# A change to a kernel

A Trainium2 kernel in raw Bass. Each change is traced through the code before it is run; then its result is given, and at the end why.

## The kernel

This version passes the check below. Parts that the changes do not touch are left out, as marked.

~~~python
import concourse.bass as bass
from concourse import mybir
from contextlib import ExitStack
from itertools import count
def gnn_two_layers(nc, A, out):
    fp32, bf16, i32 = mybir.dt.float32, mybir.dt.bfloat16, mybir.dt.int32
    ALU, ACT, AX = mybir.AluOpType, mybir.ActivationFunctionType, mybir.AxisListType
    P = 128
    N, D = A["x"].shape
    E = A["src"].shape[0]
    TY = A["L1_gnn_edge_emb"].shape[0]
    WIN = P - TY
    NT = -(-N // WIN)
    LAST = N - (NT - 1) * WIN
    GN = 4
    NG = NT // GN
# ... lines 17 to 20 left out
    BLK = 32
    FLD = 5
    NB = ER * ROW // BLK
    SG = 4
    RB = P // BLK
    SLOTS = (E + NT * (BLK - 1 + P - 1)) // P
    NGR = -(-SLOTS // SG)
    SLOTS = NGR * SG
    assert NGR % 2 == 1 and NGR % 3 == 2 and NGR <= P
    RC = -(-SLOTS * RB // P)
# ... lines 31 to 43 stand in the diff
        p, n = ap2.shape
        return ap2.rearrange("p (a n) -> p a n", a=1).to_broadcast([p, m, n])
    def bi(ap2, m):
        p, n = ap2.shape
        return ap2.rearrange("p (n a) -> p n a", a=1).to_broadcast([p, n, m])
    def prow(ap1, p):
        return ap1.rearrange("(a n) -> a n", a=1).to_broadcast([p, ap1.shape[0]])
    top = ExitStack()
    with top:
        def sbt(name, shape, dt, ctx=top):
            return ctx.enter_context(nc.sbuf_tensor(name, shape, dt))
        ps = top.enter_context(nc.psum_tensor("ps", [P, 8 * 512], fp32))
        x = sbt("x_sb", [WIN, NT * D], fp32)
        acc = sbt("acc", [P, (NT + 1) * 2 * P], fp32)
        ident = sbt("ident", [P, P], fp32)
        iof = sbt("iof", [P, P], fp32)
        pcol = sbt("pcol", [P, 1], fp32)
        srcs = sbt("srcs", [P, NGR * SG], i32)
        edgef = sbt("edgef", [P, NGR * 4 * SG], fp32)
# ... lines 63 to 73 left out
        rpart = halves[0:TY, 0:3 * D]
        ACW0 = 2 * WIN
        ACW1 = 2 * WIN + TY
        x3 = x[:, :].rearrange("p (t d) -> p t d", t=NT)
# ... lines 78 to 89 stand in the diff
            bpool = s("bpool", [WIN, D], fp32)
            bself = s("bself", [WIN, D], fp32)
# ... lines 92 to 120 left out
            wantf = s("wantf", [NGR, SG * RB], fp32)
            want_i = s("want_i", [NGR, SG * RB], i32)
# ... lines 123 to 130 stand in the diff
            flds3 = flds[0:NGR, :].rearrange("p (f e) -> p f e", f=FLD)
# ... lines 132 to 139 stand in the diff
            sd = s("sd", [WIN, GN], fp32)
            rs = s("rs", [WIN, GN], fp32)
# ... lines 142 to 150 left out
            late_in = sem("late1_in")
            vec_ready = sem("vec_ready")
            vec_taken = sem("vec_taken")
# ... lines 154 to 159 stand in the diff
            io_set = sem("io_set")
            id_set = sem("id_set")
# ... lines 162 to 172 left out
            nat_in = sem("nat_in")
            rows_ready = sem("rows_ready")
            rows_out = sem("rows_out")
# ... lines 176 to 200 left out
            def _(eng):
                eng.wait_ge(pads_set, 1)
                full = (ER - 1) * ROW
                for f, name, off in ((1, "dst", 0), (3, "dst", 1), (0, "src", 0), (2, "edge_type_16", 0)):
                    dst_cols = slice(f * ROW, (f + 1) * ROW)
                    eng.dma_start(nat_i[0:ER - 1, dst_cols],
                                  A[name][off:off + full].rearrange("(p e) -> p e", e=ROW)).then_inc(edges_in, 16)
                    eng.dma_start(nat_i[ER - 1:ER, f * ROW:f * ROW + EL - off],
                                  A[name][off + full:E].rearrange("(p e) -> p e", p=1)).then_inc(edges_in, 16)
# ... lines 210 to 215 stand in the diff
                eng.dma_start(bpool[:, :], prow(A["L0_gnn_b_pool"], WIN)).then_inc(bias_in, 16)
                eng.dma_start(bself[:, :], prow(A["L0_gnn_b_self"], WIN)).then_inc(bias_in, 16)
                eng.dma_start(bneigh[:, :], prow(A["L0_gnn_b_neigh"], WIN)).then_inc(bias_in, 16)
# ... lines 219 to 228 left out
                eng.dma_start(wins[:, :], win_d.rearrange("(a c) -> a c", a=1)).then_inc(want_in, 16)
                eng.wait_ge(recs_in, 16 * RC)
# ... lines 231 to 237 stand in the diff
                first = (SG * RB - 1) * FLD * BLK + last_dst
                with nc.allow_non_contiguous_dma(reason="one element of each group"):
# ... lines 240 to 249 stand in the diff
                eng.wait_ge(edges_in, 160)
                with nc.allow_non_contiguous_dma(reason="vectors of a few hundred elements as columns"):
                    for t, name in ((task, "L1_gnn_task_embedding"), (mab1, "L1_gnn_ma_b1"), (mab2, "L1_gnn_ma_b2"),
                                    (uab1, "L1_gnn_ua_b1"), (uab2, "L1_gnn_ua_b2"), (msgb, "L1_gnn_msg_b")):
                        eng.dma_start(t, A[name].rearrange("(k p) -> p k", p=P)).then_inc(params_in, 16)
# ... lines 255 to 281 left out
                def h0(i):
# ... lines 283 to 286 left out
                    for k in range(GN):
                        ins = eng.activation(h[:, k * D:(k + 1) * D], x[:, bass.ds((i * GN + k) * D, D)], ACT.Relu,
                                             scale=rs[:, k:k + 1], bias=nb[:, k:k + 1])
                    ins.then_inc(h_ready, 1)
                def turn(i):
                    eng.wait_ge(t_ready, i + 1)
                    src = bank(0, 2).rearrange("p (k c) -> p k c", k=GN)[:, :, 0:2 * WIN]
                    eng.activation(hT[:, :].rearrange("p (k c) -> p k c", k=GN), src, ACT.Copy).then_inc(hT_ready, 1)
# ... lines 295 to 309 left out
            def _(eng):
                eng.memset(ident[:, :], 0.0).then_inc(id_set, 1)
                eng.wait_ge(id_set, 1)
                eng.affine_select(out=ident[:, :], in_=ident[:, :], compare_op=ALU.not_equal, fill=1.0,
                                  base=0, pattern=[[-1, P]], channel_multiplier=1).then_inc(id_set, 1)
# ... lines 315 to 339 left out
            def _(eng):
# ... lines 341 to 388 left out
                for f in range(FLD):
                    for k in range(SG):
                        ins = eng.transpose(bank(f)[:, k * NGR:(k + 1) * NGR],
                                            flds[0:NGR, f * GW + k * P:f * GW + (k + 1) * P], ident[0:NGR, 0:NGR])
                    ins.then_inc(cols_ready, 1)
            @block.vector
# ... lines 395 to 400 stand in the diff
                eng.memset(ones[:, :], 1.0)
# ... lines 402 to 434 left out
                eng.scalar_tensor_tensor(out=blk4[:, :, 4, :], in0=be(same[:, :]), scalar=-2 * NPAD, in1=be(nat_f[:, 0:ROW]),
                                         op0=ALU.mult, op1=ALU.add).then_inc(blk_ready, 1)
                for w in range(1, NT + 1):
                    if w > 4:
# ... lines 439 to 445 stand in the diff
                eng.wait_ge(prep, next(step))
                eng.tensor_copy(s_i[:, :], s_f[:, :]).then_inc(starts_read, 1)
                eng.wait_ge(starts_read, 1)
                eng.tensor_scalar(fb_i[:, :], s_i[:, :], BLK.bit_length() - 1, None, ALU.arith_shift_right).then_inc(prep, 1)
# ... lines 450 to 527 left out
                w0b = bi(w0[:, :], P)
# ... lines 529 to 535 stand in the diff
                e4k = e4.rearrange("p (k e) -> p k e", k=SG)
# ... lines 537 to 543 stand in the diff
                    if f == 0:
                        eng.tensor_copy(srcs[:, :].rearrange("p (g k) -> p g k", k=SG), src)
# ... lines 546 to 551 stand in the diff
            if not isinstance(n, int) or n > 0:
                eng.wait_ge(sem, n)
        def over_groups(eng, step, ring, lag, ahead=0, back=4):
            first = -(-back // ring) * ring
            turns = (NGR - ahead - first) // ring
            for g in range(first):
                step(g, g % ring, g // ring)
            with eng.Fori(0, turns) as i:
                for r in range(ring):
# ... lines 561 to 575 stand in the diff
            regs = [eng.alloc_register(name=f"win{n}_{k}") for k in range(SG)]
            eng.load(regs, wins[0:1, bass.ds(g * SG, SG)])
# ... lines 578 to 607 stand in the diff
            ab1, emb, rsb, rres = (up[0:TY, a:a + D] for a in (1024, 1280, 1536, 1792))
            rres2 = up[0:TY, 2048:2304]
            upb1 = up[0:WIN, 2304:2560]
            params_in = sem2("params2_in")
            rows_in = sem2("rows_in")
            late_in = sem2("late_in")
            tps = sem2("tps")
            tv = sem2("tv")
# ... lines 616 to 668 stand in the diff
                for k in range(2):
                    ins = eng.transpose(bank(0)[:, k * TY:(k + 1) * TY], emb[:, k * P:(k + 1) * P], ident[0:TY, 0:TY])
# ... lines 671 to 692 left out
                eng.wait_ge(tv, T_MC)
                for k in range(2):
                    eng.matmul(bank(5)[0:TY, 0:D], embT[:, k * TY:(k + 1) * TY], mc[:, k * D:(k + 1) * D], start=k == 0, stop=False)
                for jh in range(2):
# ... lines 697 to 736 stand in the diff
                eng.tensor_scalar(gain[:, :], gain[:, :], 0.5, 1.0, ALU.mult, ALU.add).then_inc(done, 1)
                eng.wait_ge(done, next(one))
# ... lines 739 to 767 left out
                eng.wait_ge(done, next(one))
                eng.tensor_copy(rpart[:, 2 * D:3 * D], rres2).then_inc(done, 1)
                eng.wait_ge(tps, 4)
                eng.tensor_tensor(c2[:, :], bank(6)[0:WIN, 0:D], upb1, ALU.add)
# ... lines 772 to 801 stand in the diff
            step(0)
            with eng.Fori(0, NG - 1 - ahead) as i:
# ... lines 804 to 807 left out
        with b3:
            def s(name, shape, dt):
                return sbt(name, shape, dt, b3)
            def sem(name):
                return b3.enter_context(nc.semaphore(name))
# ... lines 813 to 825 left out
            zeros = s("zeros", [P, GN * ACW0], fp32)
            zeroed = sem("zeroed_b")
# ... lines 828 to 833 stand in the diff
            rs_ready = sem("rs_ready_b")
# ... lines 835 to 854 left out
            def _(eng):
                def step(i):
                    if has_tiles(i):
                        to = ph_d[bass.ds(i * (GN * WIN), GN * WIN), :].rearrange("(k p) d -> p k d", p=WIN)
                        eng.wait_ge(h_ready, i + 1)
                        eng.sem_inc(hop_s, 1)
                        eng.dma_start(to[:, :, D:2 * D], h[:, :].rearrange("p (k d) -> p k d", k=GN)).then_inc(h_stored, 16)
# ... lines 862 to 868 stand in the diff
            def _(eng):
# ... lines 870 to 898 left out
            def _(eng):
                def step(i):
                    if has_tiles(i):
# ... lines 902 to 906 left out
                        for k in range(GN):
                            ins = eng.activation(h[:, k * D:(k + 1) * D], x[:, bass.ds((i * GN + k) * D, D)], ACT.Relu,
                                                 scale=rs[:, k:k + 1], bias=nb[:, k:k + 1])
                        ins.then_inc(h_ready, 1)
                    if has_tiles(i - 1):
# ... lines 912 to 927 left out
                        eng.sem_inc(hop_a, 1)
                        eng.activation(up[0:WIN, bass.ds((i - 1) * (GN * D), GN * D)], bank(6, 2)[0:WIN, :], ACT.Copy).then_inc(u_out, 1)
                over_tiles(eng, step)
            @block.gpsimd
# ... lines 932 to 937 stand in the diff
                    eng.sem_inc(hop_p, 1)
                    eng.tensor_copy(nT[:, :], acc[:, bass.ds(i * (GN * ACW0), GN * ACW0)]).then_inc(nt_ready, 1)
                    eng.wait_ge(nt_ready, i + 1)
                    eng.sem_inc(hop_p, 1)
                    eng.tensor_copy(acc[:, bass.ds(i * (GN * ACW0), GN * ACW0)], zeros[:, :])
# ... lines 943 to 983 left out
        with b4:
            RING = 6
            def ring4(name, shape, dt, n=RING):
                return [sbt(f"{name}{r}", shape, dt, b4) for r in range(n)]
            def sem4(name):
                return b4.enter_context(nc.semaphore(name))
            gath = [attw] + ring4("gath1_", [P, SG * 2 * D], fp32, RING - 1)
            curi = ring4("curi1_", [P, SG], i32)
# ... lines 992 to 998 left out
            cur_ready = sem4("cur_ready1")
            got = [sem4(f"got1_{r}") for r in range(RING)]
# ... lines 1001 to 1017 left out
                def step(g, r, n):
                    wait(eng, hot_ready, g - 1)
                    key_r = key[r % 2]
                    eng.dma_start(key_r[0:WIN, :], prow(node_row_d[bass.ds(g * GW, GW)], WIN)).then_inc(key_in[r % 2], 16)
                    eng.dma_start(key_r[WIN:P, :], prow(type_row_d[bass.ds(g * GW, GW)], TY)).then_inc(key_in[r % 2], 16)
# ... lines 1023 to 1025 left out
                def step(g, r, n):
                    eng.wait_ge(cur_ready, g + 1)
                    wait(eng, sums_ready, g - 5)
                    eng.sem_inc(hop_p, 1)
                    for k in range(SG):
                        eng.indirect_dma_start(gath[r][:, k * 2 * D:(k + 1) * 2 * D], None, ph_d[:, :],
                                               bass.IndirectOffsetOnAxis(ap=curi[r][:, k:k + 1], axis=0)).then_inc(got[r], 16)
# ... lines 1033 to 1137 left out
        with b5:
            def s(name, shape, dt):
                return sbt(name, shape, dt, b5)
            def sem(name):
                return b5.enter_context(nc.semaphore(name))
# ... lines 1143 to 1217 left out
                def step(i):
                    if has_tiles(i + 1):
                        add_c2(i + 1)
                    eng.wait_ge(h1_in, i * 16 + 16)
                    hg = h1[:, :].rearrange("p (k d) -> p k d", k=GN)
                    eng.tensor_tensor(hg, hg, bc(upb2[:, :], GN), ALU.add).then_inc(hb_ready, 1)
                    xg = x3[:, bass.ds(i * GN, GN), :]
                    eng.tensor_tensor(xg, xg, bc(lnb[:, :], GN), ALU.add).then_inc(xb_ready, 1)
# ... lines 1226 to 1355 left out
def kernel(**inputs):
# ... lines 1357 to 1367 left out
    for i, (shape, dtype) in enumerate(_OUTS):
        dt = _mybir.dt.from_np(_np.dtype(dtype))
        outs.append(nc.dram_tensor(f"out_{i}_dram", shape, dt, kind="ExternalOutput").ap())
# ... lines 1371 to 1373 left out
~~~

## The check

Each version is built for the chip and then run in the instruction-level simulator with its race detector on. The run must end, and the outputs must be finite and agree with the reference within bounds. A version can fail by a data race, a semaphore race, a deadlock, NaN or inf, wrong values, a read of memory that it has not written, or a refusal by the build. The simulator fills memory that was never written with NaN and refuses most reads of bytes that still belong to an earlier tile.

## Change 1, to the kernel above

~~~diff
--- before.py
+++ after.py
@@ -31,13 +31,23 @@
     NPAD = 4000.0
     NEG = 3.0e38
     GW = SG * P
+    CH = -(-E // P)
+    CL = E - (P - 1) * CH
+    BJ = 8
+    NBJ = -(-CH // BJ)
+    HJ = 8
+    NHJ = -(-CH // HJ)
+    GJ = 4
+    NGJ = -(-CH // GJ)
+    assert 0 < CL <= CH
+    hist_d = nc.dram_tensor("hist_d", [P * CH + 1, D], fp32, kind="Internal").ap()
+    link_d = nc.dram_tensor("link_d", [P], fp32, kind="Internal").ap()
     blocks_d = nc.dram_tensor("blocks_d", [NB + 1, FLD * BLK], fp32, kind="Internal").ap()
     want_d = nc.dram_tensor("want_d", [RC * P], i32, kind="Internal").ap()
     rec_d = nc.dram_tensor("rec_d", [RC * P, FLD * BLK], fp32, kind="Internal").ap()
     win_d = nc.dram_tensor("win_d", [SLOTS], i32, kind="Internal").ap()
     node_row_d = nc.dram_tensor("node_row_d", [SLOTS * P], bf16, kind="Internal").ap()
     type_row_d = nc.dram_tensor("type_row_d", [SLOTS * P], bf16, kind="Internal").ap()
-    start_row_d = nc.dram_tensor("start_row_d", [SLOTS * P], bf16, kind="Internal").ap()
     hp_d = nc.dram_tensor("hp_d", [NT * WIN, D], fp32, kind="Internal").ap()
     ph_d = nc.dram_tensor("ph_d", [NT * WIN, 2 * D], fp32, kind="Internal").ap()
     def bc(ap2, m):
@@ -78,12 +88,27 @@
         edgef4 = edgef[:, :].rearrange("p (g f k) -> p g f k", g=NGR, f=4)
         def bank(b, n=1):
             return ps[:, b * 512:(b + n) * 512]
+        mc = sbt("mc", [P, 2 * D], fp32)
+        em = sbt("em", [TY, D], fp32)
+        c2 = sbt("c2", [WIN, D], fp32)
+        upw2 = sbt("upw2", [P, 2 * D], fp32)
+        w2b = sbt("w2b", [P, D], fp32)
+        b2c = sbt("b2c", [P, 1], fp32)
+        esc = sbt("esc", [P, 1], fp32)
+        chains = ExitStack()
+        chain_src = sbt("chain_src", [P, CH], i32, chains)
+        chain_dst = sbt("chain_dst", [P, CH], i32, chains)
+        chain_w = sbt("chain_w", [P, CH], fp32, chains)
+        chain_next = sbt("chain_next", [P, 1], i32, chains)
+        chain_prev = sbt("chain_prev", [P, 1], i32, chains)
+        first_sems = []
         b1 = ExitStack()
         with b1:
             def s(name, shape, dt):
                 return sbt(name, shape, dt, b1)
             def sem(name):
-                return b1.enter_context(nc.semaphore(name))
+                first_sems.append(nc.alloc_semaphore(name))
+                return first_sems[-1]
             wraw = s("wraw", [P, 3 * 2 * D], fp32)
             wpT = s("wpT", [P, 2 * D], fp32)
             wsT = s("wsT", [P, 2 * D], fp32)
@@ -123,8 +148,8 @@
             want_pad = s("want_pad", [1, RC * P - SLOTS * RB], i32)
             want = s("want", [P, RC], i32)
             recs = s("recs", [P, RC * FLD * BLK], fp32)
-            nat = s("nat", [NGR, SG * RB * FLD * BLK], fp32)
-            nat4 = nat[:, :].rearrange("p (b f e) -> p b f e", f=FLD, e=BLK)
+            nat = acc[0:NGR, 0:SG * RB * FLD * BLK]
+            nat4 = nat.rearrange("p (b f e) -> p b f e", f=FLD, e=BLK)
             prev = s("prev", [NGR, 1], fp32)
             dsts = s("dsts", [NGR, GW + 1], fp32)
             flds = s("flds", [P, FLD * GW], fp32)
@@ -132,8 +157,6 @@
             junk = flds[:, 0:4 * ROW]
             row_n = s("row_n", [NGR, GW], bf16)
             row_t = s("row_t", [NGR, GW], bf16)
-            row_s = s("row_s", [NGR, GW], bf16)
-            eqp = s("eqp", [NGR, GW], fp32)
             st = s("st", [WIN, GN * 6], fp32)
             mv = s("mv", [WIN, GN * 2], fp32)
             ve = s("ve", [WIN, GN], fp32)
@@ -154,6 +177,7 @@
             pads_set = sem("pads_set")
             x_pad = sem("x_pad")
             edges_in = sem("edges_in")
+            chain_in = sem("chain_in")
             x_in = sem("x_in")
             w_in = sem("w_in")
             bias_in = sem("bias_in")
@@ -210,6 +234,15 @@
                 w1 = A["edge_weight1"].rearrange("e o -> (e o)")
                 eng.dma_start(nat_w[0:ER - 1, :], w1[0:full].rearrange("(p e) -> p e", e=ROW)).then_inc(edges_in, 16)
                 eng.dma_start(nat_w[ER - 1:ER, 0:EL], w1[full:E].rearrange("(p e) -> p e", p=1)).then_inc(edges_in, 16)
+                most = (P - 1) * CH
+                for t, a in ((chain_src, A["src"]), (chain_dst, A["dst"]), (chain_w, w1)):
+                    eng.dma_start(t[0:P - 1, :], a[0:most].rearrange("(p e) -> p e", e=CH)).then_inc(chain_in, 16)
+                    eng.dma_start(t[P - 1:P, 0:CL], a[most:E].rearrange("(p e) -> p e", p=1)).then_inc(chain_in, 16)
+                rows_of = A["dst"][0:most].rearrange("(p e) -> p e", e=CH)
+                with nc.allow_non_contiguous_dma(reason="one element of each run"):
+                    eng.dma_start(chain_next[0:P - 2, :], rows_of[1:P - 1, 0:1]).then_inc(chain_in, 16)
+                    eng.dma_start(chain_next[P - 2:P - 1, :], A["dst"][most:most + 1].rearrange("(p e) -> p e", e=1)).then_inc(chain_in, 16)
+                    eng.dma_start(chain_prev[1:P, :], rows_of[:, CH - 1:CH]).then_inc(chain_in, 16)
                 for n, name in enumerate(("L0_gnn_W_pool", "L0_gnn_W_self", "L0_gnn_W_neigh")):
                     eng.dma_start(wraw[:, n * 2 * D:(n + 1) * 2 * D].rearrange("p (o i) -> p o i", o=2),
                                   A[name].rearrange("(o p) i -> p o i", p=P)).then_inc(w_in, 16)
@@ -231,7 +264,7 @@
                 eng.dma_start(rec_d.rearrange("(c p) f -> p c f", p=P),
                               recs[:, :].rearrange("p (c f) -> p c f", c=RC)).then_inc(recs_out, 16)
                 eng.wait_ge(recs_out, 16)
-                eng.dma_start(nat[:, :], rec_d[0:SLOTS * RB, :].rearrange("(g b) f -> g (b f)", g=NGR)).then_inc(nat_in, 16)
+                eng.dma_start(nat, rec_d[0:SLOTS * RB, :].rearrange("(g b) f -> g (b f)", g=NGR)).then_inc(nat_in, 16)
                 last_dst = 1 * BLK + BLK - 1
                 per = SG * RB * FLD * BLK
                 flat = rec_d.rearrange("r f -> (r f)")
@@ -240,10 +273,11 @@
                     eng.dma_start(prev[1:NGR, :],
                                   flat[0:(NGR - 1) * per].rearrange("(g c) -> g c", c=per)[:, first:first + 1])\
                        .then_inc(nat_in, 16)
-                eng.wait_ge(rows_ready, 3)
-                for d, t in ((node_row_d, row_n), (type_row_d, row_t), (start_row_d, row_s)):
+                eng.wait_ge(rows_ready, 2)
+                for d, t in ((node_row_d, row_n), (type_row_d, row_t)):
                     eng.dma_start(d.rearrange("(g e) -> g e", g=NGR), t[:, :]).then_inc(rows_out, 16)
-                eng.wait_ge(rows_out, 48)
+                eng.wait_ge(rows_out, 32)
+                eng.wait_ge(chain_in, 144)
             @block.scalar
             def _(eng):
                 eng.wait_ge(x_pad, 1)
@@ -395,6 +429,11 @@
             def _(eng):
                 eng.memset(nat_i[:, :].rearrange("p (f e) -> p f e", f=4)[:, 0:3:2, :], 0)
                 eng.memset(nat_i[:, :].rearrange("p (f e) -> p f e", f=4)[:, 1:4:2, :], int(NPAD))
+                eng.memset(chain_src[:, :], 0)
+                eng.memset(chain_dst[:, :], int(NPAD))
+                eng.memset(chain_w[:, :], 0.0)
+                eng.memset(chain_next[:, :], int(NPAD))
+                eng.memset(chain_prev[:, :], -1)
                 eng.memset(nat_w[:, :], 0.0).then_inc(pads_set, 1)
                 eng.memset(x[:, (NT - 1) * D:NT * D], 0.0).then_inc(x_pad, 1)
                 eng.memset(cnt[:, :], 0.0)
@@ -439,7 +478,6 @@
                         eng.wait_ge(cnt_ready, w - 4)
                     eng.tensor_scalar(junk[0:ER, w % 4 * ROW:(w % 4 + 1) * ROW], nat_f[:, 0:ROW], float(w * WIN), 0.0,
                                       ALU.is_lt, ALU.add, accum_out=cnt[:, w:w + 1]).then_inc(cnt_ready, 1)
-                eng.memset(acc[:, :], 0.0)
                 eng.wait_ge(starts_ready, 1)
                 eng.wait_ge(cnt_ready, NT)
                 eng.tensor_copy(s_f[:, :], bank(3)[0:NGR, 0:NT + 1]).then_inc(prep, 1)
@@ -529,7 +567,6 @@
                 eng.wait_ge(prep, next(step))
                 eng.tensor_tensor(flds3[:, 1, :].rearrange("p (k e) -> p k e", k=SG),
                                   dsts[:, 1:GW + 1].rearrange("p (k e) -> p k e", k=SG), w0b, ALU.subtract)
-                eng.tensor_tensor(eqp[:, :], dsts[:, 1:GW + 1], dsts[:, 0:GW], ALU.is_equal)
                 e4 = flds3[:, 4, :]
                 eng.tensor_copy(e4.rearrange("p (b e) -> p b e", e=BLK), nat4[:, :, 4, :]).then_inc(prep, 1)
                 eng.wait_ge(prep, next(step))
@@ -537,7 +574,6 @@
                 eng.tensor_tensor(e4k, e4k, w0b, ALU.subtract).then_inc(flds_ready, 1)
                 eng.tensor_copy(row_n[:, :], flds3[:, 1, :]).then_inc(rows_ready, 1)
                 eng.tensor_copy(row_t[:, :], flds3[:, 2, :]).then_inc(rows_ready, 1)
-                eng.tensor_scalar(row_s[:, :], eqp[:, :], -1.0, NEG, ALU.add, ALU.mult).then_inc(rows_ready, 1)
                 for f in range(FLD):
                     eng.wait_ge(cols_ready, f + 1)
                     src = bank(f)[:, 0:SG * NGR].rearrange("p (k g) -> p g k", k=SG)
@@ -546,6 +582,7 @@
                     else:
                         at = {3: 0, 4: 1, 2: 2, 1: 3}[f]
                         eng.tensor_copy(edgef4[:, :, at, :], src)
+        nc.clear_and_free_semaphores(first_sems)
         def has(g):
             return not isinstance(g, int) or 0 <= g < NGR
         def wait(eng, sem, n):
@@ -561,15 +598,6 @@
                     step(i * ring + (first + r), r, i + first // ring)
             for g in range(first + turns * ring, NGR + lag):
                 step(g, g % ring, g // ring)
-        qw = sbt("qw", [P, (NT + 1) * 3 * D], bf16)
-        qw3 = qw[:, :].rearrange("p (w c) -> p w c", w=NT + 1)
-        mc = sbt("mc", [P, 2 * D], fp32)
-        em = sbt("em", [TY, D], fp32)
-        c2 = sbt("c2", [WIN, D], fp32)
-        upw2 = sbt("upw2", [P, 2 * D], fp32)
-        w2b = sbt("w2b", [P, D], fp32)
-        b2c = sbt("b2c", [P, 1], fp32)
-        esc = sbt("esc", [P, 1], fp32)
         load_no = count()
         def windows(eng, g):
             n = next(load_no)
@@ -578,30 +606,70 @@
             return [eng.snap(r, donate=True, min_val=0, max_val=NT) for r in regs]
         b2 = ExitStack()
         with b2:
-            def s2(name, shape, dt):
-                return [sbt(f"{name}{r}", shape, dt, b2) for r in range(2)]
+            def s(name, shape, dt):
+                return sbt(name, shape, dt, b2)
+            def s2(name, shape, dt, n=2):
+                return [sbt(f"{name}{r}", shape, dt, b2) for r in range(n)]
             def sem2(name):
                 return b2.enter_context(nc.semaphore(name))
-            gath = s2("gath", [P, SG * D], fp32)
-            curi = s2("curi", [P, SG], i32)
-            gw = s2("gw", [P, SG * D], fp32)
-            mask = s2("mask", [P, GW], bf16)
-            scan = s2("scan", [P, 2 * GW], fp32)
-            rowm = s2("rowm", [P, SG * D], fp32)
-            ends = s2("ends", [P, SG * WIN], fp32)
-            cur_ready = sem2("cur_ready")
-            got = [sem2(f"got{r}") for r in range(2)]
-            mask_in = [sem2(f"mask_in{r}") for r in range(2)]
+            RINGG = 6
+            RINGH = 2
+            own = s("own", [P, CH], fp32)
+            low = s("low", [P, CH], fp32)
+            quo = s("quo", [P, CH], fp32)
+            tail = s("tail", [P, CH], fp32)
+            smask = s("smask", [P, CH], fp32)
+            node_b = s("node_b", [P, CH], bf16)
+            win_b = s("win_b", [P, CH], bf16)
+            place_i = s("place_i", [P, CH], i32)
+            part_i = s("part_i", [P, CH], i32)
+            off = s("off", [P, CH], fp32)
+            hi_b = s("hi_b", [P, CH], bf16)
+            lo_b = s("lo_b", [P, CH], bf16)
+            iob = s("iob", [P, P], bf16)
+            edge = s("edge", [P, 16], fp32)
+            gath = s2("gath", [P, GJ * D], fp32, RINGG)
+            hist = s2("hist", [P, HJ * D], fp32, RINGH)
+            first_state = s("first_state", [P, D], fp32)
+            zrow = s("zrow", [1, D], fp32)
+            node_hot = s2("node_hot", [P, BJ * WIN], bf16)
+            win_hot = s2("win_hot", [P, BJ * NT], bf16)
+            win_pos = s2("win_pos", [P, BJ * 2 * NT], bf16)
+            end_f = s("end_f", [WIN, NT], fp32)
+            end_z = s("end_z", [WIN, NT], fp32)
+            end_i = s("end_i", [WIN, NT], i32)
+            keep = s("keep", [WIN, NT], fp32)
+            tied_b = s("tied_b", [P, WIN], fp32)
+            tied_w = s("tied_w", [P, NT], fp32)
+            tied = s("tied", [P, NT * WIN], fp32)
+            link = s("link", [P, P], fp32)
+            run = s("run", [P, 2 * (P + 1)], fp32)
+            carry = s("carry", [P, D], fp32)
+            ngb = [gath[r][0:WIN, :] for r in range(2)]
+            prep2 = sem2("prep2")
+            io_set2 = sem2("io_set2")
+            got = [sem2(f"got{r}") for r in range(RINGG)]
             gw_ready = sem2("gw_ready")
+            stepped = sem2("stepped")
+            saved = [sem2(f"saved{r}") for r in range(RINGH)]
+            hot_made = sem2("hot_made")
+            hot_used = sem2("hot_used")
+            ends_in = sem2("ends_in")
+            ends_out = sem2("ends_out")
+            tied_ready = sem2("tied_ready")
+            tied_in = sem2("tied_in")
+            link_set = sem2("link_set")
+            link_out = sem2("link_out")
+            link_in = sem2("link_in")
             turned = sem2("turned")
-            scanned = sem2("scanned")
+            ran = sem2("ran")
             unturned = sem2("unturned")
-            rows_back = sem2("rows_back")
-            ends_ready = sem2("ends_ready")
-            selected = sem2("selected")
-            summed = sem2("summed")
-            hop_p2 = sem2("hop_p2")
-            hop_a2 = sem2("hop_a2")
+            carried = sem2("carried")
+            ngot = [sem2(f"ngot{r}") for r in range(2)]
+            chosen = sem2("chosen")
+            merged = sem2("merged")
+            n_turned = sem2("n_turned")
+            n_put = sem2("n_put")
             v3 = sbt("v3", [P, 2], fp32, b2)
             c1 = sbt("c1", [P, 2], fp32, b2)
             vw, ubB, taskB, c1B, embT = (up[:, a:b] for a, b in ((0, 512), (512, 736), (736, 768), (768, 800), (800, 832)))
@@ -616,53 +684,66 @@
             done = sem2("done_b")
             T_TASK, T_EMB, T_VW, T_MC = range(1, 5)
             block = b2.enter_context(nc.Block())
+            def state_at(j):
+                return hist[j // HJ % RINGH][:, j % HJ * D:(j % HJ + 1) * D]
+            def row_at(j):
+                return gath[j // GJ % RINGG][:, j % GJ * D:(j % GJ + 1) * D]
+            def in_batch(q):
+                return min(BJ, CH - q * BJ)
             @block.sync
             def _(eng):
                 eng.dma_start(emb, A["L1_gnn_edge_emb"]).then_inc(params_in, 16)
                 eng.dma_start(ab1, prow(A["L1_gnn_att_b1"], TY)).then_inc(rows_in, 16)
                 eng.dma_start(upb1, prow(A["L1_gnn_up_b1"], WIN)).then_inc(rows_in, 16)
-                def step(g, r, n):
-                    wait(eng, scanned, (g - 1) * 2)
-                    eng.dma_start(mask[r][:, :], prow(start_row_d[bass.ds(g * GW, GW)], P)).then_inc(mask_in[r], 16)
-                over_groups(eng, step, 2, 0, back=6)
                 eng.dma_start(upw2[:, :].rearrange("p (k n) -> p k n", n=D),
                               A["L1_gnn_up_W2"].rearrange("(k p) n -> p k n", p=P)).then_inc(late_in, 16)
                 eng.dma_start(w2b[:, :], prow(A["L1_gnn_att_W2"].rearrange("d o -> (d o)"), P)).then_inc(late_in, 16)
                 eng.dma_start(b2c[:, :], prow(A["L1_gnn_att_b2"], P)).then_inc(late_in, 16)
                 eng.dma_start(esc[:, :], prow(A["L1_gnn_edge_scale"], P)).then_inc(late_in, 16)
-                eng.wait_ge(done, 10)
-                eng.dma_start(qw3[WIN:P, :, :], bc(rpart, NT + 1)).then_inc(late_in, 16)
-                eng.wait_ge(late_in, 80)
+                eng.wait_ge(link_set, 1)
+                eng.dma_start(link_d.rearrange("(p o) -> p o", o=1), edge[:, 6:7]).then_inc(link_out, 16)
+                eng.dma_start(hist_d[P * CH:P * CH + 1, :], zrow[:, :]).then_inc(link_out, 16)
+                eng.wait_ge(link_out, 32)
+                eng.dma_start(link[:, :], prow(link_d, P)).then_inc(link_in, 16)
+                for q in range(NHJ):
+                    j0, j1 = q * HJ, min(CH, (q + 1) * HJ)
+                    eng.wait_ge(stepped, j1)
+                    eng.dma_start(hist_d[0:P * CH, :].rearrange("(p j) f -> p (j f)", p=P)[:, j0 * D:j1 * D],
+                                  hist[q % RINGH][:, 0:(j1 - j0) * D]).then_inc(saved[q % RINGH], 16)
+                eng.wait_ge(late_in, 64)
             @block.gpsimd
             def _(eng):
-                def step(g, r, n):
-                    eng.wait_ge(cur_ready, g + 1)
-                    wait(eng, gw_ready, g - 1)
-                    eng.sem_inc(hop_p2, 1)
-                    for k in range(SG):
-                        eng.indirect_dma_start(gath[r][:, k * D:(k + 1) * D], None, hp_d[:, :],
-                                               bass.IndirectOffsetOnAxis(ap=curi[r][:, k:k + 1], axis=0)).then_inc(got[r], 16)
-                over_groups(eng, step, 2, 0, back=6)
+                eng.iota(place_i[:, :], [[1, CH]], base=1, channel_multiplier=CH).then_inc(io_set2, 1)
+                for q in range(NGJ):
+                    if q >= RINGG:
+                        eng.wait_ge(stepped, (q - RINGG + 1) * GJ)
+                    for j in range(q * GJ, min(CH, (q + 1) * GJ)):
+                        eng.indirect_dma_start(row_at(j), None, hp_d[:, :],
+                                               bass.IndirectOffsetOnAxis(ap=chain_src[:, j:j + 1], axis=0)).then_inc(got[q % RINGG], 16)
+                for r in range(RINGH):
+                    eng.wait_ge(saved[r], 16 * len(range(r, NHJ, RINGH)))
+                eng.wait_ge(link_out, 32)
+                eng.wait_ge(ends_out, 1)
+                for i in range(NG):
+                    if i >= 2:
+                        eng.wait_ge(n_turned, i - 1)
+                    for k in range(GN):
+                        t = i * GN + k
+                        eng.indirect_dma_start(ngb[i % 2][:, k * D:(k + 1) * D], None, hist_d[:, :],
+                                               bass.IndirectOffsetOnAxis(ap=end_i[:, t:t + 1], axis=0)).then_inc(ngot[i % 2], 16)
             @block.scalar
             def _(eng):
-                for r in range(2):
-                    eng.activation(curi[r][:, :], srcs[:, r * SG:(r + 1) * SG], ACT.Copy).then_inc(cur_ready, 1)
-                def step(g, r, n):
-                    if has(g):
-                        eng.wait_ge(got[r], (n + 1) * (16 * SG))
-                        wait(eng, turned, g - 1)
-                        eng.sem_inc(hop_a2, 1)
-                        for k in range(SG):
-                            ins = eng.activation(gw[r][:, k * D:(k + 1) * D], gath[r][:, k * D:(k + 1) * D], ACT.Copy,
-                                                 scale=edgef[:, bass.ds(g * (4 * SG) + k, 1)])
-                        ins.then_inc(gw_ready, 1)
-                    if has(g + 2):
-                        eng.activation(curi[r][:, :], srcs[:, bass.ds(g * SG + 2 * SG, SG)], ACT.Copy).then_inc(cur_ready, 1)
-                    if has(g - 2):
-                        wait(eng, selected, g - 3)
-                        eng.wait_ge(unturned, g - 1)
-                        eng.activation(rowm[r][:, :], bank(4, 2), ACT.Copy).then_inc(rows_back, 1)
-                over_groups(eng, step, 2, 2, 2, back=6)
+                for j in range(CH):
+                    q = j // GJ
+                    if j % GJ == 0:
+                        eng.wait_ge(got[q % RINGG], (q // RINGG) * (16 * GJ) + 16 * min(GJ, CH - q * GJ))
+                    eng.activation(row_at(j), row_at(j), ACT.Copy, scale=chain_w[:, j:j + 1]).then_inc(gw_ready, 1)
+                eng.wait_ge(unturned, 1)
+                eng.activation(carry[:, :], bank(5)[:, 0:D], ACT.Copy).then_inc(carried, 1)
+                for i in range(NG):
+                    eng.wait_ge(n_turned, i + 1)
+                    eng.activation(acc[:, i * GN * ACW0:(i + 1) * GN * ACW0].rearrange("p (k c) -> p k c", k=GN),
+                                   bank(4 + 2 * (i % 2), 2).rearrange("p (k c) -> p k c", k=GN)[:, :, 0:ACW0], ACT.Copy).then_inc(n_put, 1)
             @block.tensor
             def _(eng):
                 eng.wait_ge(params_in, 16)
@@ -697,40 +778,65 @@
                     ins = eng.matmul(bank(5)[0:TY, 0:D], c1B[:, jh * TY:(jh + 1) * TY], upw1[:, (2 + jh) * D:(3 + jh) * D],
                                      start=False, stop=jh == 1)
                 ins.then_inc(tps, 1)
-                eng.wait_ge(tv, T_MC + 1)
-                def step(g, r, n):
-                    if has(g):
-                        wait(eng, scanned, (g - 1) * 2)
-                        eng.wait_ge(gw_ready, g + 1)
-                        for k in range(SG):
-                            for hf in range(2):
-                                ins = eng.transpose(bank(2 * r + hf)[:, k * P:(k + 1) * P],
-                                                    gw[r][:, k * D + hf * P:k * D + hf * P + P], ident[:, :])
-                        ins.then_inc(turned, 1)
-                    if has(g - 1):
-                        wait(eng, rows_back, g - 1)
-                        eng.wait_ge(scanned, g * 2)
-                        for k in range(SG):
-                            for hf in range(2):
-                                ins = eng.transpose(bank(4, 2)[:, k * D + hf * P:k * D + hf * P + P],
-                                                    scan[1 - r][:, hf * GW + k * P:hf * GW + (k + 1) * P], ident[:, :])
-                        ins.then_inc(unturned, 1)
-                    if has(g - 3):
-                        eng.wait_ge(ends_ready, g - 2)
-                        eng.wait_ge(rows_back, g - 2)
-                        for k in range(SG):
-                            if k % 2 == 0:
-                                wait(eng, summed, (g - 4) * SG + k + 2 if not isinstance(g, int) or g > 3 else 0)
-                            for hf in range(2):
-                                ins = eng.matmul(bank(6, 2)[:, k * 256 + hf * WIN:k * 256 + (hf + 1) * WIN],
-                                                 rowm[1 - r][:, k * D + hf * P:k * D + hf * P + P],
-                                                 ends[1 - r][:, k * WIN:(k + 1) * WIN], start=True, stop=True)
-                        ins.then_inc(selected, 1)
-                over_groups(eng, step, 2, 3, back=6)
+                for q in range(NBJ):
+                    eng.wait_ge(hot_made, q + 1)
+                    for k in range(in_batch(q)):
+                        j = q * BJ + k
+                        ins = eng.matmul(bank(2)[0:WIN, 0:2 * NT], node_hot[q % 2][:, k * WIN:(k + 1) * WIN],
+                                         win_pos[q % 2][:, k * 2 * NT:(k + 1) * 2 * NT], start=j == 0, stop=j == CH - 1)
+                    ins.then_inc(hot_used, 1)
+                ins = eng.matmul(bank(3)[0:WIN, 0:NT], tied_b[:, :], tied_w[:, :], start=True, stop=True)
+                ins.then_inc(ends_in, 1)
+                eng.wait_ge(stepped, CH)
+                for hf in range(2):
+                    ins = eng.transpose(bank(4)[:, hf * P:(hf + 1) * P], state_at(CH - 1)[:, hf * P:(hf + 1) * P], ident[:, :])
+                ins.then_inc(turned, 1)
+                eng.wait_ge(ran, 2)
+                for hf in range(2):
+                    ins = eng.transpose(bank(5)[:, hf * P:(hf + 1) * P], run[:, hf * (P + 1):hf * (P + 1) + P], ident[:, :])
+                ins.then_inc(unturned, 1)
+                eng.wait_ge(carried, 1)
+                def choose(i):
+                    if i >= 2:
+                        eng.wait_ge(merged, i - 1)
+                    for k in range(GN):
+                        t = i * GN + k
+                        ins = eng.matmul(bank(2 * (i % 2), 2)[0:WIN, k * D:(k + 1) * D], tied[:, t * WIN:(t + 1) * WIN], carry[:, :],
+                                         start=True, stop=True)
+                    ins.then_inc(chosen, 1)
+                def turn(i):
+                    eng.wait_ge(merged, i + 1)
+                    if i >= 2:
+                        eng.wait_ge(n_put, i - 1)
+                    for k in range(GN):
+                        for hf in range(2):
+                            ins = eng.transpose(bank(4 + 2 * (i % 2), 2)[:, k * 256 + hf * WIN:k * 256 + (hf + 1) * WIN],
+                                                ngb[i % 2][:, k * D + hf * P:k * D + hf * P + P], ident[0:WIN, 0:WIN])
+                    ins.then_inc(n_turned, 1)
+                eng.wait_ge(ends_out, 1)
+                choose(0)
+                for i in range(NG):
+                    if i + 1 < NG:
+                        choose(i + 1)
+                    turn(i)
             @block.vector
             def _(eng):
+                step = count(1)
+                def after(ins):
+                    ins.then_inc(prep2, 1)
+                    eng.wait_ge(prep2, next(step))
+                eng.memset(zrow[:, :], 0.0)
+                eng.memset(run[:, :], 0.0)
+                eng.memset(first_state[:, :], 0.0)
+                eng.tensor_copy(iob[:, :], iof[:, :])
+                eng.tensor_copy(edge[:, 0:1], chain_prev[:, :])
+                eng.tensor_copy(edge[:, 1:2], chain_next[:, :])
+                after(eng.tensor_copy(own[:, :], chain_dst[:, :]))
+                eng.memset(smask[:, 0:1], -NEG)
+                eng.tensor_tensor(tail[:, 0:CH - 1], own[:, 0:CH - 1], own[:, 1:CH], ALU.not_equal)
+                after(eng.tensor_tensor(tail[:, CH - 1:CH], own[:, CH - 1:CH], edge[:, 1:2], ALU.not_equal))
+                after(eng.tensor_scalar(smask[:, 1:CH], tail[:, 0:CH - 1], -NEG, None, ALU.mult))
                 one = count(1)
-                eng.memset(qw[:, NT * 3 * D:(NT + 1) * 3 * D], 0.0)
                 for k in range(2):
                     ins = eng.tensor_copy(taskB[:, k * TY:(k + 1) * TY], task[:, k:k + 1].to_broadcast([P, TY]))
                 ins.then_inc(tv, 1)
@@ -772,30 +878,104 @@
                 eng.tensor_copy(mc[:, :], bank(7)).then_inc(tv, 1)
                 eng.wait_ge(tps, 5)
                 eng.tensor_copy(em[:, :], bank(5)[0:TY, 0:D]).then_inc(tv, 1)
-                def step(g, r, n):
-                    if has(g - 4):
-                        w = windows(eng, g - 4)
-                        eng.wait_ge(selected, g - 3)
-                    for k in range(SG):
-                        if has(g - 4):
-                            to = acc[:, bass.ds(w[k] * ACW0, ACW0)]
-                            wait(eng, summed, (g - 4) * SG + k)
-                            eng.tensor_tensor(to, bank(6, 2)[:, k * 256:k * 256 + ACW0], to, ALU.add).then_inc(summed, 1)
-                        if has(g - 2):
-                            ins = eng.tensor_scalar(ends[r][:, k * WIN:(k + 1) * WIN], iof[:, 0:WIN],
-                                                    edgef[:, bass.ds((g - 2) * (4 * SG) + SG + k, 1)], None, ALU.is_equal)
-                    if has(g - 2):
-                        ins.then_inc(ends_ready, 1)
-                    if has(g):
-                        eng.wait_ge(mask_in[r], (n + 1) * 16)
-                        wait(eng, unturned, g - 1)
-                        wait(eng, scanned, g * 2)
-                        eng.wait_ge(turned, g + 1)
-                        for hf in range(2):
-                            start = 0.0 if isinstance(g, int) and g == 0 else scan[1 - r][:, (hf + 1) * GW - 1:(hf + 1) * GW]
-                            eng.tensor_tensor_scan(scan[r][:, hf * GW:(hf + 1) * GW], mask[r][:, :], bank(2 * r + hf),
-                                                   start, ALU.add, ALU.max).then_inc(scanned, 1)
-                over_groups(eng, step, 2, 4, back=6)
+                def chain(j):
+                    if j % HJ == 0 and j // HJ >= RINGH:
+                        q = j // HJ
+                        eng.wait_ge(saved[q % RINGH], 16 * (q // RINGH))
+                    if j > 0:
+                        eng.wait_ge(stepped, j)
+                    eng.wait_ge(gw_ready, j + 1)
+                    eng.scalar_tensor_tensor(out=state_at(j), in0=state_at(j - 1) if j else first_state[:, :],
+                                             scalar=smask[:, j:j + 1], in1=row_at(j), op0=ALU.add, op1=ALU.max).then_inc(stepped, 1)
+                def split_nodes():
+                    after(eng.tensor_scalar(quo[:, :], own[:, :], 1.0 / WIN, 0.5 / WIN - 0.5, ALU.mult, ALU.add))
+                    after(eng.tensor_copy(part_i[:, :], quo[:, :]))
+                    after(eng.tensor_copy(quo[:, :], part_i[:, :]))
+                    after(eng.scalar_tensor_tensor(out=low[:, :], in0=quo[:, :], scalar=float(-WIN), in1=own[:, :],
+                                                   op0=ALU.mult, op1=ALU.add))
+                    eng.wait_ge(io_set2, 1)
+                    after(eng.tensor_scalar(off[:, :], low[:, :], 0.0, None, ALU.is_lt))
+                    after(eng.tensor_tensor(quo[:, :], quo[:, :], off[:, :], ALU.subtract))
+                    after(eng.tensor_scalar(off[:, :], low[:, :], float(WIN), None, ALU.is_ge))
+                    after(eng.tensor_tensor(quo[:, :], quo[:, :], off[:, :], ALU.add))
+                    after(eng.scalar_tensor_tensor(out=low[:, :], in0=quo[:, :], scalar=float(-WIN), in1=own[:, :],
+                                                   op0=ALU.mult, op1=ALU.add))
+                    eng.tensor_copy(node_b[:, :], low[:, :])
+                    eng.tensor_copy(edge[:, 9:10], quo[:, 0:1])
+                    after(eng.tensor_scalar(part_i[:, :], place_i[:, :], 8, None, ALU.arith_shift_right))
+                    eng.tensor_copy(hi_b[:, :], part_i[:, :])
+                    after(eng.scalar_tensor_tensor(out=lo_b[:, :], in0=part_i[:, :], scalar=-256.0, in1=place_i[:, :],
+                                                   op0=ALU.mult, op1=ALU.add))
+                    after(eng.scalar_tensor_tensor(out=quo[:, :], in0=quo[:, :], scalar=1.0, in1=tail[:, :], op0=ALU.add, op1=ALU.mult))
+                    after(eng.tensor_scalar(win_b[:, :], quo[:, :], -1.0, None, ALU.add))
+                def links():
+                    eng.tensor_tensor(edge[:, 2:3], own[:, 0:1], edge[:, 0:1], ALU.is_equal)
+                    eng.tensor_tensor(edge[:, 3:4], own[:, 0:1], own[:, CH - 1:CH], ALU.is_equal)
+                    after(eng.tensor_scalar(edge[:, 4:5], tail[:, CH - 1:CH], -1.0, 1.0, ALU.mult, ALU.add))
+                    eng.tensor_tensor(edge[:, 5:6], edge[:, 2:3], edge[:, 3:4], ALU.mult)
+                    after(eng.tensor_tensor(edge[:, 7:8], edge[:, 3:4], edge[:, 4:5], ALU.mult))
+                    eng.tensor_scalar(edge[:, 6:7], edge[:, 5:6], -1.0, NEG, ALU.add, ALU.mult).then_inc(link_set, 1)
+                    after(eng.tensor_scalar(edge[:, 7:8], edge[:, 7:8], -1.0, 1.0, ALU.mult, ALU.add))
+                    after(eng.tensor_tensor(edge[:, 8:9], edge[:, 7:8], edge[:, 2:3], ALU.mult))
+                def tie():
+                    first = slice(0, 1)
+                    eng.tensor_scalar(tied_b[:, :], iof[:, 0:WIN], low[:, first], None, ALU.is_equal)
+                    eng.tensor_scalar(tied_w[:, :], iof[:, 0:NT], edge[:, 9:10], edge[:, 8:9], ALU.is_equal, ALU.mult).then_inc(tied_ready, 1)
+                    eng.wait_ge(tied_ready, 1)
+                    for t in range(NT):
+                        ins = eng.tensor_scalar(tied[:, t * WIN:(t + 1) * WIN], tied_b[:, :], tied_w[:, t:t + 1], None, ALU.mult)
+                    ins.then_inc(tied_ready, 1)
+                def batch(q):
+                    n, r = in_batch(q), q % 2
+                    if q >= 2:
+                        eng.wait_ge(hot_used, q - 1)
+                    jj = slice(q * BJ, q * BJ + n)
+                    eng.tensor_tensor(node_hot[r][:, 0:n * WIN].rearrange("p (k c) -> p k c", k=n), bc(iob[:, 0:WIN], n),
+                                      bi(node_b[:, jj], WIN), ALU.is_equal)
+                    w3 = win_hot[r][:, 0:n * NT].rearrange("p (k c) -> p k c", k=n)
+                    after(eng.tensor_tensor(w3, bc(iob[:, 0:NT], n), bi(win_b[:, jj], NT), ALU.is_equal))
+                    wp = win_pos[r][:, 0:n * 2 * NT].rearrange("p (k h c) -> p k h c", k=n, h=2)
+                    eng.tensor_tensor(wp[:, :, 0, :], w3, bi(hi_b[:, jj], NT), ALU.mult)
+                    eng.tensor_tensor(wp[:, :, 1, :], w3, bi(lo_b[:, jj], NT), ALU.mult).then_inc(hot_made, 1)
+                def ends():
+                    eng.wait_ge(ends_in, 1)
+                    after(eng.tensor_scalar(end_f[:, :], bank(2)[0:WIN, 0:NT], 256.0, None, ALU.mult))
+                    eng.tensor_scalar(keep[:, :], bank(3)[0:WIN, 0:NT], -1.0, NEG, ALU.add, ALU.mult)
+                    after(eng.tensor_tensor(end_f[:, :], bank(2)[0:WIN, NT:2 * NT], end_f[:, :], ALU.add))
+                    after(eng.tensor_scalar(end_z[:, :], end_f[:, :], 0.0, float(P * CH + 1), ALU.is_equal, ALU.mult))
+                    after(eng.scalar_tensor_tensor(out=end_f[:, :], in0=end_f[:, :], scalar=-1.0, in1=end_z[:, :],
+                                                   op0=ALU.add, op1=ALU.add))
+                    eng.tensor_copy(end_i[:, :], end_f[:, :]).then_inc(ends_out, 1)
+                links()
+                for j in range(CH):
+                    chain(j)
+                    if j == 3:
+                        split_nodes()
+                    if j == 5:
+                        tie()
+                    if j >= 8 and j % 4 == 0 and (j - 8) // 4 < NBJ:
+                        batch((j - 8) // 4)
+                    if j == 8 + 4 * NBJ:
+                        ends()
+                eng.wait_ge(link_in, 16)
+                eng.wait_ge(turned, 1)
+                for hf in range(2):
+                    o = hf * (P + 1)
+                    eng.tensor_tensor_scan(run[:, o + 1:o + P + 1], link[:, :], bank(4)[:, hf * P:(hf + 1) * P], -NEG,
+                                           ALU.add, ALU.max).then_inc(ran, 1)
+                for i in range(NG):
+                    eng.wait_ge(ngot[i % 2], (i // 2 + 1) * (16 * GN))
+                    eng.wait_ge(chosen, i + 1)
+                    for k in range(GN):
+                        t = i * GN + k
+                        nk = ngb[i % 2][:, k * D:(k + 1) * D]
+                        ins = eng.scalar_tensor_tensor(out=nk, in0=bank(2 * (i % 2), 2)[0:WIN, k * D:(k + 1) * D],
+                                                       scalar=keep[:, t:t + 1], in1=nk, op0=ALU.add, op1=ALU.max)
+                    ins.then_inc(merged, 1)
+                eng.wait_ge(tied_ready, 2)
+        chains.close()
+        qw = sbt("qw", [P, (NT + 1) * 3 * D], bf16)
+        qw3 = qw[:, :].rearrange("p (w c) -> p w c", w=NT + 1)
         def has_tiles(i):
             return not isinstance(i, int) or 0 <= i < NG
         def over_tiles(eng, step, lag=1, ahead=0):
@@ -828,6 +1008,7 @@
             nt_ready = sem("nt_ready")
             n_ready = sem("n_ready")
             x1_ready = sem("x1_ready")
+            types_in = sem("types_in")
             bn = sem("bn_b")
             var_ready = sem("var_ready_b")
             sd_ready = sem("sd_ready_b")
@@ -862,7 +1043,9 @@
                         eng.wait_ge(p_out, i + 1)
                         eng.sem_inc(hop_s, 1)
                         eng.dma_start(to[:, :, 0:D], pb[:, :].rearrange("p (k d) -> p k d", k=GN)).then_inc(p_stored, 16)
+                eng.dma_start(qw3[WIN:P, :, :], bc(rpart, NT + 1)).then_inc(types_in, 16)
                 over_tiles(eng, step, 0)
+                eng.wait_ge(types_in, 16)
                 eng.wait_ge(h_stored, 16 * NG)
                 eng.wait_ge(p_stored, 16 * NG)
             @block.tensor
@@ -932,6 +1115,7 @@
             def _(eng):
                 eng.memset(zeros[:, :], 0.0)
                 eng.memset(acc[:, NT * ACW0:(NT + 1) * ACW1], 0.0).then_inc(zeroed, 1)
+                eng.memset(qw[0:WIN, NT * 3 * D:(NT + 1) * 3 * D], 0.0)
                 eng.wait_ge(zeroed, 1)
                 def step(i):
                     wait(eng, n_ready, i)
~~~

### Trace

**Step 1. Inventory of the diff.**
- Constants CH, CL, BJ, HJ, GJ; DRAM `hist_d` and `link_d` added, `start_row_d` removed.
- `mc`, `em`, `c2`, `upw2`, `w2b`, `b2c`, `esc` move earlier; a `chains` stack holds `chain_src`, `chain_dst`, `chain_w`, `chain_next`, `chain_prev`.
- b1 semaphores come from `alloc_semaphore` and are freed by `clear_and_free_semaphores`.
- `nat` becomes a view of `acc`; `row_s`, `eqp` and the `acc` memset go.
- Sync in b1: nine chain loads and the wait for 144; the row waits become 2 and 32.
- b2: scan over groups replaced by CH steps, rings of 6 (`gath`) and 2 (`hist`), end positions in banks 2 and 3, link scan in banks 4 and 5, merge in banks 0 to 3, turn-back in banks 4 to 7.
- `qw` is allocated after `chains.close()`; its type rows are loaded and last window zeroed in b3.

**Step 2. Loads in b1.** Three tensors with two DMAs each, plus three single-column DMAs, make 9 × 16 = 144, matching `eng.wait_ge(chain_in, 144)`. The memsets precede `nat_w`'s `.then_inc(pads_set, 1)` on Vector, and sync waits on `pads_set`. `chain_next[0:P - 2]` takes 126 values from `rows_of[1:P - 1]`; row 126 takes `dst[most]`; row 127 keeps 4000. `chain_prev` row 0 keeps -1. Every byte is written.

**Step 3. `nat` inside `acc`.** The width is 4·4·5·32 = 2560 columns. Its DMA is the writer and the removed memset was an earlier Vector writer, so that conflict is gone. Does b2 still need zeros? Formerly sums were added into `acc`. Now Scalar writes `acc[:, i * GN * ACW0:...]` for every i, all 128 partitions and NT·224 columns; b3 zeroes the tail window.

**Step 4. Semaphore release.** The b1 semaphores are cleared after the block's context closes, so b1's waits are behind. Whether the builder helper has a barrier of its own is not printed. No printed b1 increment is left pending: `chain_in` and `rows_out` are waited in full.

**Step 5. Gather ring.** Batches q = 0..5 run free. q = 6 waits `stepped` ≥ 4, so rows 0..3 of slot 0 are consumed. Scalar waits `(q // RINGG) * 64 + 16 * min(...)`: 64, then 128. Batch q+6 is issued only after q is used, so one slot never has two batches in flight on one semaphore. Scalar scales in place, then Vector waits `gw_ready` ≥ j+1. No cycle: slot release depends on steps that need only earlier batches.

**Step 6. Hist ring.** j = 0..7 fill `hist[0]` and 8..15 `hist[1]`; j = 16 waits `saved[0]` ≥ 16, and reads state 15 in `hist[1]`. j = 24 waits `saved[1]` ≥ 16, reading `hist[0]`. Sync stores q after `stepped` ≥ its end. At j = 32 the wait is `saved[0]` ≥ 32, with exactly two stores issued by then. Each step waits `stepped` ≥ j, covering the same-engine read after write.

**Step 7. End positions.** `quo` = own/112 + 0.5/112 − 0.5, made an integer. own = 0 gives −0.4955, so 0; own = 111 gives 0.4955, so 0; own = 112 gives 0.5045, 1 if rounded and 0 if truncated, and the `is_ge` correction repairs the latter. `low` is at most 111. The position p·CH + j + 1 splits into hi = place>>8 and lo ≤ 255, exact in bf16 for hi ≤ 256, meaning CH ≤ 513. Pads have tail 0, giving `win_b` = −1. One tail per node leaves one term in each accumulated sum. A node without edges gets −1 + P·CH + 1 = P·CH, the zero row.

**Step 8. Hot ring and the call of `ends`.** `batch(q)` waits `hot_used` ≥ q−1; for q = 2 that is one use. Tensor waits `hot_made` ≥ q+1. The last batch comes at j = 8 + 4(NBJ−1), `ends` at 8 + 4·NBJ. With CH near 100, NBJ = 13 and j = 60 is in range; only a CH of about 16 or less misses it. E is not printed, but `NGR % 3 == 2`, `NGR % 2 == 1` and the window padding imply a kernel of far more edges.

**Step 9. Links.** `edge5` = 1 when all of a partition continues its predecessor, so `edge6` is 0 there, otherwise −NEG. `edge8` marks the partition where a carried run ends, once per node. `run[:, p]` is the state before p, with column 0 zero. Does the scan overflow? At p = 0, `link` = −3e38 and the start is −3e38; the sum exceeds fp32 and is −inf inside the instruction. `ALU.max` with finite bank 4 data then yields the data. Only that value is written, so no inf reaches memory. The later −NEG additions act on ordinary values.

**Step 10. Bank conflicts.** The removed `eng.wait_ge(tv, T_MC + 1)` kept Tensor off bank 5 until `em` was copied. Now bank 2's first matmul waits `hot_made`, which Vector increments after the `em` copy. Bank 5 is rewritten only after `ran` ≥ 2, also later on Vector. Bank 3 is read for `keep` before `ends_out`; `choose(1)` writes banks 2 and 3 after that wait. `turn(0)` writes banks 4 and 5 after `ran` and `carried`. `choose(2)` needs `merged` ≥ 1 and `turn(2)` needs `n_put` ≥ 1. Each reader is passed.

**Step 11. `ngb` on `gath[0]` and `gath[1]`.** Gpsimd waits all `saved` counts, implying `stepped` reached CH, then `link_out` 32 and `ends_out`. i = 2 waits `n_turned` ≥ 1, so slot 0 has been turned. `ngot` targets are 64, 64, 128. Vector's merge takes one PSUM input and one SBUF input starting at partition 0; legal. `zrow` is set before `link_set`, and `link_d` is read after `link_out` 32.

**Step 12. Same-engine hazards.** `links` and `split_nodes` put `after` before dependent reads; `edge5` is followed by a waited instruction before `edge6`. `edge[:, 9:10]` copies `quo` before its rewrite. `tied` waits `tied_ready` 1, and Tensor reads it after `ends_out`.

**Step 13. b3.** The type rows go to partitions 112..127 and the memset to 0..111, so they are disjoint; sync waits `types_in` 16. `rpart` was finished in b2. Whether left-out b3 lines reuse `halves` is not visible. b2's four late loads match 64. Space: `nat`, `row_s`, `eqp` go in b1; b2 drops `qw`, `gw`, `scan`, `rowm` and `ends` against 24 KiB of `gath` and 16 KiB of `hist`. No exact total can be formed.

**Step 14. Weighing.** No certain fault was found. The riskiest new access is the reuse of `gath[0:2]` by the history gather, closed by `eng.wait_ge(saved[r], ...)` and `eng.wait_ge(n_turned, i - 1)`. Residual doubts are the unprinted clear helper, the reuse of `halves` and the transient −inf. The forecast is a pass.

Verdict before the run: it passes the check (chance of passing: 75 in 100).

### Result

The version failed with a semaphore race.

~~~text
SemaphoreRace: SP (I-771) increments semaphore 131:params2_in from 0 to 16 but is not ordered after Pool (I-767), which cleared it: on hardware the increment may land before that and be discarded.
~~~

## Trying a fix

The message says that Pool's I-767 cleared semaphore 131 and that SP's I-771, which raises `params2_in` from 0 to 16, is not ordered after that clear. The first SP instruction of b2 is `eng.dma_start(emb, A["L1_gnn_edge_emb"]).then_inc(params_in, 16)`. The change put `nc.clear_and_free_semaphores(first_sems)` after b1, outside its `with`, and b2 then takes the freed numbers. Leaving b1's block orders the old uses before the clear; nothing printed makes SP wait for Pool afterwards. Number 131 likely belonged to a b1 semaphore. Step 4 checked only the side before the clear. A repair has to order every reuse after the clear. Allocation through `b1.enter_context(nc.semaphore(name))` did so before the change, and b2 to b5 use it; no other printed place calls the helper.

~~~diff
--- before.py
+++ after.py
@@ -102,5 +102,4 @@
         chain_next = sbt("chain_next", [P, 1], i32, chains)
         chain_prev = sbt("chain_prev", [P, 1], i32, chains)
-        first_sems = []
         b1 = ExitStack()
         with b1:
@@ -108,6 +107,5 @@
                 return sbt(name, shape, dt, b1)
             def sem(name):
-                first_sems.append(nc.alloc_semaphore(name))
-                return first_sems[-1]
+                return b1.enter_context(nc.semaphore(name))
             wraw = s("wraw", [P, 3 * 2 * D], fp32)
             wpT = s("wpT", [P, 2 * D], fp32)
@@ -583,5 +581,4 @@
                         at = {3: 0, 4: 1, 2: 2, 1: 3}[f]
                         eng.tensor_copy(edgef4[:, :, at, :], src)
-        nc.clear_and_free_semaphores(first_sems)
         def has(g):
             return not isinstance(g, int) or 0 <= g < NGR
~~~

The unordered clear disappears, and b1 takes its semaphores by the path that passed before the change. One more semaphore, `chain_in`, goes that way and is waited in full at 144. No space total changes. The remaining risk is a fault in b2 or b3 that the early stop hid: the gather and history rings, the transient -inf at the scan's start, SBUF reuse after `chains.close()`, or left-out lines. The printed waits support those, so a pass is likelier. Chance of passing: 77 in 100.

The patched version stopped with an error in the simulator.

~~~text
RuntimeError: Attempt to update semaphore #145 hop_a_c but it's being used by a software dma
~~~

### A second try, on top of the first

The first race is gone, but the first try mended it the wrong way: it dropped the clear, where only the ordering after it was missing. The new message says that `hop_a_c`, likely of b5, is updated as number 145, still marked as used by a software DMA. That mark likely comes from an earlier holder, such as one that Pool's indirect DMAs raised. Likely the numbers now run out: b2's printed list before `v3` grew from 15 semaphores to 31, and `chain_in` and `types_in` came on top, 18 more in all. `nc.clear_and_free_semaphores(first_sems)` returned b1's numbers, and likely released their DMA use as well. So allocation and release go back to the change's form, and an all-engine barrier behind the clear puts SP's `params2_in` increment, and every other reuse, after Pool.

~~~diff
--- before.py
+++ after.py
@@ -102,4 +102,5 @@
         chain_next = sbt("chain_next", [P, 1], i32, chains)
         chain_prev = sbt("chain_prev", [P, 1], i32, chains)
+        first_sems = []
         b1 = ExitStack()
         with b1:
@@ -107,5 +108,6 @@
                 return sbt(name, shape, dt, b1)
             def sem(name):
-                return b1.enter_context(nc.semaphore(name))
+                first_sems.append(nc.alloc_semaphore(name))
+                return first_sems[-1]
             wraw = s("wraw", [P, 3 * 2 * D], fp32)
             wpT = s("wpT", [P, 2 * D], fp32)
@@ -581,4 +583,6 @@
                         at = {3: 0, 4: 1, 2: 2, 1: 3}[f]
                         eng.tensor_copy(edgef4[:, :, at, :], src)
+        nc.clear_and_free_semaphores(first_sems)
+        nc.all_engine_barrier()
         def has(g):
             return not isinstance(g, int) or 0 <= g < NGR
~~~

All engines now meet after Pool's clear, so no increment of b2 can land before it, and b1's numbers serve b2 again, which should keep later blocks off a number tied to a software DMA. The second run reached `hop_a_c` without another reported fault, which speaks for b2's rings. The risks are the barrier's call, which no printed line uses, the helper's unprinted release, and wrong values seen only at the end. A pass is likelier. Chance of passing: 80 in 100.

The patched version passed the check.

The run confirms that the restored clear with `nc.all_engine_barrier()` behind it passes both refusals; it was not run on a chip. The patch cures the race and gives up only the overlap of b2's start with the clear. The first try's claim that `b1.enter_context(nc.semaphore(name))` ordered reuse after a clear has no printed support. The second's account of numbers running out, and of a DMA mark released by the helper, guesses at left-out code.

## Why change 1 failed

The tries found the race. The rule is the message's: an increment not ordered after a clear of its semaphore may be discarded. The Trainium skill's overview adds that engines run in parallel and meet only through semaphores, so Pool's clear alone holds SP back from nothing. What protected these lines before the change is not printed; a likely reading is that no b1 number was taken again so early.

The second fault has its own rule, again from the message: the simulator refuses an update such as that of `hop_a_c` on a semaphore that it still counts as used by a software DMA. Without the clear an old holder's mark likely stayed; with it restored the kernel passes. That the helper also releases the mark is likely, not printed.

On a chip. A chip could be harmed, by the message's own words: a discarded increment would leave Tensor at `eng.wait_ge(params_in, 16)` for ever (not run).

The trace in hindsight. Step 4 went wrong. It asked only whether b1's waits and increments were finished before the clear, called the rest "not printed", and closed. It never asked who might use the freed numbers next: `sem2` allocates soon after the call, and sync's `emb` load increments with no wait before it. Step 14 listed the helper as a residual doubt but named the `gath` reuse as the riskiest access; the patched version passes with that reuse unchanged.

No step counted the semaphores against the 256 on the core, of which some are reserved, or asked what freeing b1's was for. That question might have warned against dropping the clear.

Step 8 also miscounts. `ends()` needs 8 + 4·NBJ < CH. With CH = 20, NBJ is 3 and j would have to be 20, which the loop does not reach; CH = 21 reaches it. The call is missed for every CH up to 20, not about 16. The step's appeal to the asserts is also unsupported: `NGR % 2 == 1` and `NGR % 3 == 2` admit NGR = 5, where CH is at most 20. This has no bearing on the result.

To carry over. When semaphores are cleared and freed between two blocks, check both sides: that the old waits and increments are ordered before the clear, and that every increment of a semaphore taking a freed number is ordered after the clear.
